# A change to a kernel

A Trainium2 kernel in raw Bass. Each change is traced through the code before it is run; then its result is given, and at the end why.

## The inputs

From the reference program:

~~~python
kernel_name = 'mk_flamingo_gated_d1_seqx_r4_f1fa02'
~~~

The reference program's inputs, by name, type and shape:

~~~text
x: float32 [4, 512, 512]
ctx_2048: float32 [4, 512, 512]
g_xattn: float32 [1]
g_ffn: float32 [1]
L0_xattn_ln_w: float32 [512]
L0_xattn_ln_b: float32 [512]
L0_xattn_wq: float32 [2048, 512]
L0_xattn_wq_scale: float32 []
L0_xattn_q_in_scale: float32 [512]
L0_xattn_wqx: float32 [2048, 512]
L0_xattn_wqx_scale: float32 []
L0_xattn_qx_in_scale: float32 [512]
L0_xattn_wk: float32 [1024, 512]
L0_xattn_wk_scale: float32 []
L0_xattn_k_in_scale: float32 [512]
L0_xattn_wv: float32 [1024, 512]
L0_xattn_wv_scale: float32 []
L0_xattn_v_in_scale: float32 [512]
L0_xattn_w_kv_x: float32 [2048, 512]
L0_xattn_qln_w: float32 [128]
L0_xattn_qln_b: float32 [128]
L0_xattn_kln_w: float32 [128]
L0_xattn_kln_b: float32 [128]
L0_xattn_qxln_w: float32 [128]
L0_xattn_qxln_b: float32 [128]
L0_xattn_kxln_w: float32 [128]
L0_xattn_kxln_b: float32 [128]
L0_xattn_wproj: float32 [512, 4096]
L0_xattn_proj_w_scale: float32 []
L0_xattn_proj_in_scale: float32 []
L0_xattn_proj_smooth: float32 [4096]
L0_ffn_w_gate_up: float32 [4096, 512]
L0_ffn_w_down: float32 [512, 2048]
~~~

## The kernel

This version passes the check below. Parts that the changes do not touch are left out, as marked.

~~~python
from contextlib import ExitStack
import concourse.bass as bass
from concourse import mybir
ALU = mybir.AluOpType
ACT = mybir.ActivationFunctionType
AX = mybir.AxisListType.X
F32 = mybir.dt.float32
F16 = mybir.dt.float16
BF16 = mybir.dt.bfloat16
U16 = mybir.dt.uint16
RMAX = bass.bass_isa.ReduceOp.max
EPS = 1e-5
MAGIC = 12582912.0
NB, S, DM, D, NG = 4, 512, 512, 128, 8
NT = NB * 4
NIT = NB * NG
SLOTS = 16
NSLOT = NIT * SLOTS
NHC = NIT * 4
VSCALE = 2.0 ** -14
PSCALE = 2.0 ** 11
HEAD_VEC = [0, 0, 1, 1, 2, 3]
HEAD_ORDER = [0, 4, 1, 5, 2, 3]
RATIO_OF = [0, 0, 1, 1, 2, 3]
FIRST, PAST = -26, NSLOT + 20
PVLAG = 9
PVS = ((0,), (1, 2), (3,), ())
GEMM_AT = 9
TILES = ((0, 0), (0, 1), (1, 0), (1, 1), (2, 0), (2, 1), (3, 0), (3, 1))
HEADS_AT = (10, 12, 14, 16, 18, 22)
FACTORS_AT = 6
TILE_LOAD = (-8, -4, -3, -1, -13, -12)
RAMP_LOAD = (-27, -26, -25, -20, -20, -19)
W0_AT = -22
PREP = {"mean": 2, "near": 3, "far": 4, "hi": 5, "lo": 6}
KV_AT = {"spread": 3, "whole": 4, "fac": 5}
KV_PREP = {"part": 2, "mid": 6, "hi": 7, "lo": 8}
STORE_W = 10
POOL_HI = 2
ACT_NORM = 2 * 4
WG_AT, CAT_AT, X2_AT = (444, 490), (474, 498), 507
RAMP = -4
OUT_AT = {"clip": 17, "field": 18, "step": 19, "add": 20, "sub": (21, 23), "store": 26}
JOBS_FROM, TERN_FROM = 92, 309
SCALE_AT = {"sum": 303, "whole": 308, "fac": 309}
FLAG_AT = {"sum": 306, "whole": 324, "fac": 325}
X_AT = {
    "load": (1, 2, 3, 4),
    "stats": (6, 8, 9, 10),
    "rstd": (10,),
    "norm": (13, 14, 15, 16),
    "turn": (19, 24, 35, 51),
    "ctx": (62, 63, 64, 65),
    "quant": tuple(range(62, 102)),
    "bound": (70, 72, 74, 76),
    "cxp": (82,),
    "cxs": (83,),
    "cxw": (84,),
    "cxf": (85,),
    "mid": (90, 92, 94, 96),
    "parts": (104, 104, 104, 104),
}
EARLY = (0, 8, 16, 24, 31)
SPLIT = (23, 29)
COLS = [(0, 256, 0), (256, 512, 1), (512, 640, 2), (640, 768, 3)]
def tiles_at(n, step=0):
    it, j = divmod(n - GEMM_AT + 2 * SLOTS, SLOTS)
    return [(it, *TILES[j // 2])] if j % 2 == step and 0 <= it < NIT else []
def heads_at(n):
    out = []
    for o in range(6):
        it, j = divmod(n - HEADS_AT[o] + SLOTS, SLOTS)
        if j == 0 and 0 <= it < NIT:
            out.append((it, o))
    return out
def place_of(it, t):
    return it * 6 + (t if it < 2 else (t + 2) % 6)
def load_slot(it, t):
    return RAMP_LOAD[t] if it == 1 else (it - 2) * SLOTS + TILE_LOAD[t]
def tiles_of(n, after):
    return [(it, t) for it in range(1, NG) for t in (4, 5, 0, 1, 2, 3) if load_slot(it, t) == n - after]
def prep_at(n, what):
    return [(it, t) for it, t in tiles_of(n, PREP[what]) if t < 4]
def kv_prep_at(n, what):
    return [(it, t) for it, t in tiles_of(n, KV_PREP[what]) if t >= 4]
def kv_at(n, what):
    return [it for it in range(1, NG) if n == load_slot(it, 4) + KV_AT[what]]
def x_steps(n, what):
    b, at = divmod(n, NG * SLOTS)
    if not 0 <= b < NB - 1:
        return []
    return [(b + 1, t) for t, when in enumerate(X_AT[what]) if when == at]
def out_at(n):
    hc, t = divmod(n - PVLAG, 4)
    return [hc] if 0 <= hc < NHC and t == 2 else []
def pairs_at(n, when):
    pair, j = divmod(n - when, 8)
    return [pair] if j == 0 and 0 <= pair < NHC // 2 else []
def stored(pairs, i):
    return 16 * ((pairs - i + 2) // 3)
SUMS = [("sum", "wgu", j, j) for j in range(32)] + [("sum", "wd", j, 32 + j) for j in range(16)]
SPLITS = [("split", "wp", j, j) for j in range(32)]
JOBS = [t for i in range(16) for t in SUMS[3 * i:3 * i + 3] + SPLITS[2 * i:2 * i + 2]]
JOBS += [("scale", None, 0, 0)]
JOBS += [("tern", "wgu", j, j) for j in range(32)] + [("tern", "wd", j, 32 + j) for j in range(16)]
K0 = 6 * NG
LAST_SPLIT = max(m for m, job in enumerate(JOBS) if job[0] == "split")
LAST_SUM = max(m for m, job in enumerate(JOBS) if job[0] == "sum")
def job_slots():
    scale = JOBS.index(("scale", None, 0, 0))
    at = {JOBS_FROM + m * 8 // 3: m for m in range(scale)}
    at.update({TERN_FROM + (m - scale) * 8 // 3: m for m in range(scale, len(JOBS))})
    at[JOBS_FROM - 4] = -1
    return at
JOB_AT = job_slots()
def job_tables():
    value, before = {}, {}
    count = {}
    store, summed = {}, {}
    def up(name, m):
        count[name] = count.get(name, 0) + (16 if name.startswith(("l_st", "raw")) else 1)
        value[name, m] = count[name]
    for k in range(K0):
        up(f"raw_ld{k % 3}", k)
    for m, (what, _, _, _) in enumerate(JOBS):
        i = (K0 + m) % 2
        before[m] = (store.get(i), summed.get(i))
        if what != "scale":
            up(f"raw_ld{i}", K0 + m)
        if what == "sum":
            up("l_sum", m)
        elif what == "tern":
            up("l_t1", m)
            up("l_t2", m)
            up(f"l_st{i}", m)
            store[i] = m
        elif what == "split":
            for name in ("l_hi", "l_lo", f"l_st{i}", "l_ab"):
                up(name, m)
            store[i] = summed[i] = m
    return value, before
JV, JB = job_tables()
def wait_b_n(q, tiles):
    q.wait_ge("b_n", min(tiles, ACT_NORM))
    q.wait_ge("b_na", tiles - ACT_NORM)
def ring_tables():
    order = []
    for n in range(FIRST, PAST):
        now = [("AB"[half], it * 4 + tt) for it, tt, half in tiles_at(n)]
        now += [("T", it * 6 + o) for it, o in heads_at(n)]
        now += [("X", 4 * b + kt) for b, kt in x_steps(n, "turn")]
        now += [("W", it) for it in kv_at(n, "whole")] + [("C", b) for b, _ in x_steps(n, "cxw")]
        now += [("S", 0)] * (n == SCALE_AT["whole"]) + [("F", 0)] * (n == FLAG_AT["whole"])
        order += [(n, use) for use in now]
    bank, older = {}, {}
    last = {k: ("X0", 0) for k in range(4)}
    long, short = [5, 6, 0, 1, 2, 3], [7]
    for n, use in order:
        if n >= RAMP:
            long = [k for k in long if k >= 5]
        turn = long if use[0] in "AB" else short
        k = turn.pop(0)
        turn.append(k)
        bank[use] = k
        if k in last:
            older[use] = last[k]
        last[k] = use
    return bank, older, [last[k] for k in range(4)]
BANK, OLDER, RAMP_LAST = ring_tables()
def xy_value(b, kt, v):
    return v * 4 + kt + 1 if b == 0 else 16 * b + 4 * kt + v + 1
def xq_value(b, v):
    return v + 1 if b == 0 else 4 + 8 * (b - 1) + 2 * v + 2
class Queue:
    def __init__(self, engine, name, sems):
        self.e, self.name, self.sems = engine, name, sems
        self.passed, self.links = {}, 0
    def wait_ge(self, sem, value):
        if value > self.passed.get(sem, 0):
            self.passed[sem] = value
            self.e.wait_ge(self.sems[sem], value)
    def done(self, instruction):
        self.links += 1
        instruction.then_inc(self.sems[self.name], 1)
        self.e.wait_ge(self.sems[self.name], self.links)
SEMS = (
    "const x_ld ctx_ld w_ld0 w_ld1 raw_ld0 raw_ld1 raw_ld2 w_st0 w_st1 cat_st0 cat_st1 cat_st2 l_st0 l_st1 "
    "wg_ld wd_ld wpl_ld cat_ld0 cat_ld1 x2_ld0 x2_ld1 o_st0 o_st1 "
    "pre_v pre_p pre_a pre_h pre_r pre_f pre_w const_ready x_mv x_rs x_n x_tr xy x_w x_q "
    "cx_pt cxp cxs cxw cxf cx_md cx_hi cx_lo wxp wxs wxw wxf wx_pt wm wc w_hi w_dn gf "
    "ga gb vh vx_lo a_st b_st a_rs b_rs a_n b_n b_na hd_tr y32 hd_hi hd_lo "
    "scores mx exp rc sc hi lo tr0 tr1 tr2 tr3 pv o_y o_c o_w o_q "
    "l_sum l_r l_ar l_sc l_t1 l_t2 l_hi l_lo l_ab l_fr l_fa flag "
    "id_b pj x1 f_mv f_rs h1b h1_tr h1t gu sl hh hx h2m hq m3 h2_tr hqt dn fin "
    "pe_own dve_own act_own pool_own sp_own"
).split()
def flamingo(nc, x, ctx, w4, wkv, lnp, insc, hln, smooth, scal, wp, wgu, wd, ident, out):
    ws = nc.dram_tensor("ws", (NG, 128, 8192), F16, kind="Internal").ap()
    catd = nc.dram_tensor("catd", (NB, 128, 32, S), F16, kind="Internal").ap()
    wpld = nc.dram_tensor("wpld", (128, 32, 512), F16, kind="Internal").ap()
    wgt = nc.dram_tensor("wgt", (128, 32, 512), BF16, kind="Internal").ap()
    wdt = nc.dram_tensor("wdt", (128, 16, 512), BF16, kind="Internal").ap()
    with ExitStack() as top:
        psum = top.enter_context(nc.psum_tensor("psum", [128, 8, 512], F32))
        def sbt(stack, name, shape, dt):
            return stack.enter_context(nc.sbuf_tensor(name, shape, dt))
        c = lambda name, shape, dt=F32: sbt(top, name, shape, dt)
        idf = c("idf", [128, 128])
        ones, spread = c("ones", [128, 128]), c("spread", [128, 128])
        lnp_s, hln_s = c("lnp_s", [128, 8]), c("hln_s", [128, 4, 2])
        smo_s, scal_s = c("smo_s", [128, 32]), c("scal_s", [128, 8])
        ratio = c("ratio", [128, 4, 6])
        ysc, ybi = c("ysc", [128, 4, 4]), c("ybi", [128, 4, 4])
        eps6, mhalf = [c(f"eps6_{i}", [128, 6]) for i in range(4)], c("mhalf", [128, 8])
        hw, hb = c("hw", [128, 4]), c("hb", [128, 4])
        aco = c("aco", [128, 32])
        tg, cproj = c("tg", [128, 2]), c("cproj", [128, 1])
        wsum = c("wsum", [128, 48])
        wsc = c("wsc", [128, 8])
        wmean, magic = c("wmean", [128, 3, 5]), c("magic", [128, 1])
        wbt = c("wbt", [128, 2, 8192], F16)
        xqt = c("xqt", [128, 2, 4, 2048], BF16)
        wps = c("wps", [128, 32, 512], F16)
        cmx, wmx = c("cmx", [128, 4, 2]), c("wmx", [128, 8, 4])
        cfa, wfa = c("cfa", [128, 4]), c("wfa", [128, 8])
        kfac = [c(f"kfac{i}", [128, 4]) for i in range(4)]
        cpt = c("cpt", [128, 4])
        lsum, flag = c("lsum", [128, 35]), c("flag", [128, 1], mybir.dt.int32)
        raw = [c(f"raw{i}", [128, 768]) for i in range(3)]
        phase_a = ExitStack()
        a = lambda name, shape, dt=F32: sbt(phase_a, name, shape, dt)
        wb = [wbt[:, i, 0:6144].rearrange("p (h k n) -> p h k n", h=2, k=4) for i in range(2)]
        wkvb = [wbt[:, i, 6144:8192].rearrange("p (h k n) -> p h k n", h=2, k=4) for i in range(2)]
        xq = [xqt[:, i] for i in range(2)]
        ctxh = a("ctxh", [128, 2, 4, 512], F16)
        xt = a("xt", [128, 4, 512])
        xst, xmv, xr = a("xst", [128, 4, 6]), a("xmv", [128, 4, 2]), a("xr", [128, 4, 4])
        xh = [a(f"xh{i}", [128, 4, 6, 128]) for i in range(2)]
        ast, bst = [a(f"ast{i}", [128, 2, 6]) for i in range(2)], [a(f"bst{i}", [128, 6]) for i in range(2)]
        ars, brs = [a(f"ars{i}", [128, 2, 4]) for i in range(2)], [a(f"brs{i}", [128, 2, 2]) for i in range(2)]
        y32 = [a(f"y32_{i}", [128, 512]) for i in range(2)]
        qk = [a(f"qk{i}", [128, 6, 2, 512], F16) for i in range(2)]
        first = qk[1][:, 0, 0, :].bitcast(F32)
        cm, rcm, cv, cv2, hf, hm2, root, hr2 = (first[:, 8 * i:8 * i + 4] for i in range(8))
        ha, hm = first[:, 64:72], first[:, 72:80]
        insc_s = first[:, 96:112].rearrange("p (a b) -> p a b", a=4)
        rins = first[:, 80:96].rearrange("p (a b) -> p a b", a=4)
        vv = [a(f"vv{i}", [128, 4, 2, 2, 128], F16) for i in range(3)]
        pp = [a(f"pp{i}", [128, 2, 512], F16) for i in range(4)]
        pt = [a(f"pt{i}", [128, 2, 4, 512], F16) for i in range(2)]
        nmx = a("nmx", [128, 8])
        psm, prs = a("psm", [128, 8]), a("prs", [128, 8])
        cc, xtmp = a("cc", [128, 1024], BF16), a("xtmp", [128, 1024], BF16)
        cy = [a(f"cy{i}", [128, 1024], BF16) for i in range(3)]
        phase_a.close()
        phase_b = ExitStack()
        bb = lambda name, shape, dt=F32: sbt(phase_b, name, shape, dt)
        x1 = [bb(f"x1_{i}", [128, 512]) for i in range(3)]
        h1 = bb("h1", [128, 512])
        h1b = bb("h1b", [128, 512], BF16)
        idb = bb("idb", [128, 128], BF16)
        h1t = [bb(f"h1t{i}", [128, 4, 128], BF16) for i in range(2)]
        fst, fmv, frs = bb("fst", [128, 6]), bb("fmv", [128, 2]), bb("frs", [128, 8])
        am, am2 = [bb(f"am{i}", [128, 4]) for i in range(3)], [bb(f"am2_{i}", [128, 8]) for i in range(3)]
        sl = [bb(f"sl{i}", [128, 512]) for i in range(2)]
        fo = [bb(f"fo{i}", [128, 512]) for i in range(2)]
        wpl = bb("wpl", [128, 32, 512], F16)
        wds = bb("wds", [128, 16, 512], BF16)
        hh = bb("hh", [128, 2048])
        hq = bb("hq", [128, 2048], BF16)
        hqt = [bb(f"hqt{i}", [128, 16, 128], BF16) for i in range(2)]
        phase_b.close()
        wgs = xqt[:].rearrange("p a b c -> p (a b c)").rearrange("p (k n) -> p k n", k=4)
        cat = [wbt[:, i, :].rearrange("p (k n) -> p k n", k=32) for i in range(2)]
        xr2 = [raw[i][:, 0:512] for i in range(2)]
        late_src = {"wgu": wgu, "wd": wd, "wp": wp}
        SB = lambda n: psum[:, n % 4, :]
        OB = psum[:, 4, :]
        PJ = lambda T: psum[:, 2 if T == 1 else 0, :]
        TR = psum[:, 1, :].bitcast(BF16)
        DN = psum[:, 2, :]
        AB = [(psum[:, 3, :], psum[:, 4, :]), (psum[:, 5, :], psum[:, 6, :])]
        TR2 = psum[:, 7, :].bitcast(BF16)
        WBANK = lambda it: psum[:, BANK["W", it] if it else 4, 0:128]
        CBANK = lambda b: psum[:, BANK["C", b] if b else 4, 128:256]
        XBANK = lambda b, kt: psum[:, BANK["X", 4 * b + kt], :] if b > 0 else psum[:, kt, :]
        def out_place(hc):
            it, s = divmod(hc, 4)
            b, g = divmod(it, NG)
            return it, s, b, s // 2 * 16 + g * 2 + s % 2
        def pt_part(n):
            return pt[n // 4 % 2][:].rearrange("p u t s -> p (u t) s")[:, :, n % 4 * 128:(n % 4 + 1) * 128]
        s = {name: top.enter_context(nc.semaphore("s_" + name)) for name in SEMS}
        def attention_over(q):
            wait_b_n(q, NIT * 4)
            for name, value in (("pv", NHC), ("o_q", NHC), ("lo", NSLOT), ("hi", NSLOT), ("exp", NSLOT),
                                ("vx_lo", NIT * 4), ("hd_lo", NIT * 6), ("a_n", NIT * 4),
                                ("x_q", xq_value(NB - 1, 3)),
                                ("tr0", NSLOT * 4), ("tr1", NSLOT * 4), ("tr2", NSLOT * 4), ("tr3", NSLOT * 4),
                                ("cat_st0", stored(NHC // 2, 0)), ("cat_st1", stored(NHC // 2, 1)),
                                ("cat_st2", stored(NHC // 2, 2))):
                q.wait_ge(name, value)
        def weights_over(q):
            q.wait_ge("gb", NIT * 4)
            q.wait_ge("cx_lo", NB * 4)
            q.wait_ge("l_ab", JV["l_ab", LAST_SPLIT])
            for m in (len(JOBS) - 2, len(JOBS) - 1):
                q.wait_ge(f"l_st{(K0 + m) % 2}", JV[f"l_st{(K0 + m) % 2}", m])
        def sp_program(handle):
            q = Queue(handle, "sp_own", s)
            e = q.e
            def load_x(b, t):
                q.wait_ge("cx_lo", 4 * b)
                e.dma_start(xt[:, t, :], x[b * S + t * 128:b * S + (t + 1) * 128, :]).then_inc(s["x_ld"], 16)
            def load_ctx(b, kt):
                q.wait_ge("x_tr", 4 * b + 4)
                e.dma_start(xt[:, kt, :], ctx[b][:, kt, :]).then_inc(s["ctx_ld"], 16)
            def load_raw(it, t):
                k = place_of(it, t)
                q.wait_ge("w_dn", k - 2)
                src = wkv[it][:, (t - 4) * 512:(t - 3) * 512] if t >= 4 else w4[it][:, t * 768:(t + 1) * 768]
                e.dma_start(raw[k % 3][:, 0:src.shape[1]], src).then_inc(s[f"raw_ld{k % 3}"], 16)
            def store_w(it, k):
                cols = slice(k * 1024, (k + 1) * 1024)
                q.wait_ge("w_dn", it * 6 + 6)
                e.dma_start(ws[it][:, cols], wbt[:, it % 2, cols]).then_inc(s[f"w_st{it % 2}"], 16)
            def load_w(it, k):
                cols = slice(k * 1024, (k + 1) * 1024)
                q.wait_ge("gb", (it - 1) * 4)
                q.wait_ge(f"w_st{it % 2}", 128 * (NG // 2))
                e.dma_start(wbt[:, it % 2, cols], ws[it % NG][:, cols]).then_inc(s[f"w_ld{it % 2}"], 16)
            def turn(n):
                q.wait_ge("hi", n + 1)
                q.wait_ge("lo", n + 1)
                q.wait_ge("pv", n // 4 - 1)
                e.dma_start_transpose(pt_part(n), pp[n % 4][:].rearrange("p u t -> p (u t)")).then_inc(s[f"tr{n % 4}"], 16)
            def load_job(m):
                what, src, j, _ = JOBS[m]
                if what == "scale":
                    return
                k = K0 + m
                if m < 2:
# ... lines 343 to 350 left out
            def store_job(m):
                what, src, j, _ = JOBS[m]
                i = (K0 + m) % 2
                if what == "tern":
                    q.wait_ge("l_t2", JV["l_t2", m])
                    dst = wgt if src == "wgu" else wdt
                    e.dma_start(dst[:, j, :], raw[i][:, 512:768].bitcast(BF16)).then_inc(s[f"l_st{i}"], 16)
                elif what == "split":
                    q.wait_ge("l_lo", JV["l_lo", m])
                    e.dma_start(wpld[:, j], raw[i][:, 512:768].bitcast(F16)).then_inc(s[f"l_st{i}"], 16)
            def load_cat(u):
                b, h = divmod(u, 2)
                if u >= 2:
                    q.wait_ge("pj", 2 * (u - 2) + 2)
                for i in range(3):
                    q.wait_ge(f"cat_st{i}", stored((b + 1) * NG * 2, i))
                e.dma_start(cat[u % 2][:], catd[b][:, :, h * 256:(h + 1) * 256]).then_inc(s[f"cat_ld{u % 2}"], 16)
            def load_cat_part(u, k):
                q.wait_ge("gb", (NIT - 1 + u) * 4)
                for i in range(3):
                    q.wait_ge(f"cat_st{i}", stored(NG * 2, i))
                e.dma_start(cat[u][:, 4 * k:4 * k + 4, :], catd[0][:, 4 * k:4 * k + 4, u * 256:(u + 1) * 256]).then_inc(
                    s[f"cat_ld{u}"], 16)
            def load_x2(T):
                q.wait_ge("x1", T - 1)
                e.dma_start(xr2[T % 2], x[T * 128:(T + 1) * 128, :]).then_inc(s[f"x2_ld{T % 2}"], 16)
            def load_wg(c):
                q.wait_ge("gb", (NIT - NG * (c < 8)) * 4)
                for m in (len(JOBS) - 2, len(JOBS) - 1):
                    q.wait_ge(f"l_st{(K0 + m) % 2}", JV[f"l_st{(K0 + m) % 2}", m])
                e.dma_start(wgs[:, c // 4, c % 4 * 1024:(c % 4 + 1) * 1024].rearrange("p (c n) -> p c n", c=2),
                            wgt[:, 2 * c:2 * c + 2, :]).then_inc(s["wg_ld"], 16)
# ... lines 383 to 394 left out
            for n in range(FIRST, PAST):
                if 0 <= n - 3 < NSLOT:
                    turn(n - 3)
                nw, j = divmod(n + 7 + 2 * SLOTS, SLOTS)
                if j < 8 and NG <= nw < NIT:
                    load_w(nw, j)
# ... lines 401 to 407 left out
                for k in range(8):
                    it, at = divmod(n - STORE_W - k + 2 * SLOTS, SLOTS)
                    if at == 0 and 0 <= it < NG:
                        store_w(it, k)
# ... lines 412 to 446 left out
        def pe_program(handle):
# ... lines 448 to 467 left out
            def free_bank(use):
                if use in OLDER:
                    read(*OLDER[use])
            def w_whole(it):
                if it:
                    free_bank(("W", it))
                else:
                    q.wait_ge("cxf", 1)
                q.wait_ge("wxs", it + 1)
                e.matmul(WBANK(it), ones[:], spread[:], start=True, stop=True).then_inc(s["wxw"], 1)
            def c_whole(b):
                if b:
                    free_bank(("C", b))
                q.wait_ge("cxs", b + 1)
                e.matmul(CBANK(b), ones[:], spread[:], start=True, stop=True).then_inc(s["cxw"], 1)
            def scale_whole():
                free_bank(("S", 0))
                q.wait_ge("l_r", 1)
                e.matmul(psum[:, BANK["S", 0], 0:2], ones[:], wsc[:, 0:2], start=True, stop=True).then_inc(s["l_ar"], 1)
            def flag_whole():
                free_bank(("F", 0))
                q.wait_ge("l_fr", 1)
                e.matmul(psum[:, BANK["F", 0], 0:1], ones[:], lsum[:, 32:33], start=True,
                         stop=True).then_inc(s["l_fa"], 1)
            def x_turn(b, kt):
                bank = XBANK(b, kt)
                if b > 0:
                    free_bank(("X", 4 * b + kt))
                q.wait_ge("const", 96)
                for t in range(4):
                    q.wait_ge("x_n", 4 * b + t + 1)
                    ins = e.transpose(bank[:, t * 128:(t + 1) * 128], xt[:, t, kt * 128:(kt + 1) * 128], idf[:])
                ins.then_inc(s["x_tr"], 1)
# ... lines 501 to 535 left out
            def head(it, o):
                j, n = HEAD_ORDER[o], it * 6 + o
                free_bank(("T", n))
                bank = psum[:, BANK["T", n], :]
                if j < 4:
                    q.wait_ge("a_n", it * 4 + 4)
                else:
                    wait_b_n(q, it * 4 + 4)
                for tt in range(4):
                    ins = e.transpose(bank[:, tt * 128:(tt + 1) * 128], xh[it % 2][:, tt, j, :], idf[:])
                ins.then_inc(s["hd_tr"], 1)
            def scores(n):
                it, sl_ = divmod(n, SLOTS)
                att, h, st = sl_ // 8, sl_ // 4 % 2, sl_ % 4
                i, jq, jk = it % 2, att * 2 + h, 4 + att
                q.wait_ge("hd_lo", it * 6 + max(HEAD_ORDER.index(jq), HEAD_ORDER.index(jk)) + 1)
                q.wait_ge("lo", n - 3)
                if n < 4:
                    read(*RAMP_LAST[n])
                ss = slice(st * 128, (st + 1) * 128)
                for k, (u, w) in enumerate(((0, 0), (0, 1), (1, 0))):
                    ins = e.matmul(SB(n), qk[i][:, jq, u, ss], qk[i][:, jk, w, :], start=k == 0, stop=k == 2)
                ins.then_inc(s["scores"], 1)
            def pv(hc, t):
                it, att = hc // 4, hc % 4 // 2
                if t == 0:
                    for k in range(4):
                        q.wait_ge(f"tr{k}", 16 * (hc + 1))
                    q.wait_ge("vx_lo", it * 4 + 4)
                    q.wait_ge("o_y", hc)
                src, v = pt[hc % 2], vv[it % 3]
                for k, (u, w) in enumerate(((0, 0), (0, 1), (1, 0))):
                    ins = e.matmul(OB, v[:, t, u, att, :], src[:, w, t, :], start=t == 0 and k == 0, stop=t == 3 and k == 2)
                if t == 3:
                    ins.then_inc(s["pv"], 1)
            flag_value = []
            def project(T, k0, k1):
# ... lines 573 to 584 left out
                if k1 < 32:
                    return
                with e.If(flag_value[0] != 0):
                    e.wait_ge(s["wpl_ld"], 16)
# ... lines 589 to 591 left out
            def turn_h1(T):
                q.wait_ge("id_b", 1)
                q.wait_ge("h1b", T + 1)
                q.wait_ge("h1t", T)
                for kt in range(4):
                    ins = e.transpose(TR[:, kt * 128:(kt + 1) * 128], h1b[:, kt * 128:(kt + 1) * 128], idb[:])
                ins.then_inc(s["h1_tr"], 1)
            def gate_up(T, k):
                n = T * 4 + k
                pa, pu = AB[n % 2]
                q.wait_ge("h1t", T + 1)
                q.wait_ge("wg_ld", 256)
                q.wait_ge("hh", n - 1)
                for dst, c0 in ((pa, k * 512), (pu, 2048 + k * 512)):
                    for kt in range(4):
                        ins = e.matmul(dst, h1t[T % 2][:, kt, :], wgs[:, kt, c0:c0 + 512], start=kt == 0, stop=kt == 3)
                ins.then_inc(s["gu"], 1)
            def turn_h2(T, half_):
                n = T * 2 + half_
                q.wait_ge("hq", n + 1)
                q.wait_ge("hqt", n)
                for k in range(8):
                    c0 = half_ * 1024 + k * 128
                    ins = e.transpose(TR2[:, k * 128:(k + 1) * 128], hq[:, c0:c0 + 128], idb[:])
                ins.then_inc(s["h2_tr"], 1)
            def down(T):
                q.wait_ge("hqt", T * 2 + 2)
                q.wait_ge("wd_ld", 16)
                q.wait_ge("fin", T)
                q.wait_ge("x1", 2)
                for k in range(16):
                    ins = e.matmul(DN, hqt[T % 2][:, k, :], wds[:, k, :], start=k == 0, stop=k == 15)
                ins.then_inc(s["dn"], 1)
# ... lines 625 to 685 left out
        def dve_program(handle):
            q = Queue(handle, "dve_own", s)
            e = q.e
            def factor(bank, whole, fac, kind, n):
                q.wait_ge(kind + "w", n + 1)
                q.done(e.tensor_reduce(whole, bank, AX, ALU.max))
                q.done(e.tensor_scalar(whole, whole, 1e-30, None, ALU.max))
                q.done(e.reciprocal(fac, whole))
                e.tensor_scalar(fac, fac, 1024.0, None, ALU.mult).then_inc(s[kind + "f"], 1)
            def ctx_part(b, kt):
                q.wait_ge("ctx_ld", 64 * (b + 1))
                q.wait_ge("cxp", b)
                e.tensor_reduce(cpt[:, kt:kt + 1], xt[:, kt, :], AX, ALU.max,
                                apply_absolute_value=True).then_inc(s["cx_pt"], 1)
            def ctx_max(b):
                q.wait_ge("cx_pt", 4 * b + 4)
                e.tensor_reduce(cmx[:, b, 0:1], cpt[:], AX, ALU.max, apply_absolute_value=True).then_inc(s["cxp"], 1)
            def ctx_factor(b):
                factor(CBANK(b), cmx[:, b, 1:2], cfa[:, b:b + 1], "cx", b)
            def ctx_lo(b, kt):
                q.wait_ge("cx_hi", 4 * b + kt + 1)
                e.tensor_tensor(ctxh[:, 1, kt, :], xt[:, kt, :], ctxh[:, 0, kt, :], ALU.subtract).then_inc(s["cx_lo"], 1)
            def head_sums(it, t):
                k = place_of(it, t)
                r, h = raw[k % 3], 2 if t >= 4 else 5
                src = r[:, 0:512].rearrange("p (k n) -> p k n", k=2)[:, :, 0:128] if t >= 4 else \
                    r[:, 0:640].rearrange("p (k n) -> p k n", k=5)
                q.wait_ge(f"raw_ld{k % 3}", JV[f"raw_ld{k % 3}", k])
                q.wait_ge("wc", k - 2)
                return e.tensor_reduce(wmean[:, k % 3, 0:h], src, AX, ALU.add)
            def head_means(it, t):
                k = place_of(it, t)
                q.done(head_sums(it, t))
                e.scalar_tensor_tensor(wmean[:, k % 3, :], wmean[:, k % 3, :], -1.0 / D, ratio[:, t, 0:5],
                                       ALU.mult, ALU.mult).then_inc(s["wm"], 1)
            def kv_part(it, t):
                head_sums(it, t).then_inc(s["wx_pt"], 1)
                last = e.tensor_reduce(wmx[:, it, t - 2:t - 1], raw[place_of(it, t) % 3][:, 0:512], AX, ALU.max,
                                       apply_absolute_value=True)
                if t == 5:
                    q.done(last)
                    e.tensor_tensor(wmx[:, it, 0:1], wmx[:, it, 2:3], wmx[:, it, 3:4], ALU.max).then_inc(s["wxp"], 1)
            def kv_factor(it):
                k = place_of(it, 4) % 3
                factor(WBANK(it), wmx[:, it, 1:2], wfa[:, it:it + 1], "wx", it)
                q.wait_ge("wxf", it + 1)
                q.wait_ge("wx_pt", 2 * it + 2)
                e.tensor_scalar(wmean[:, k:k + 2, 0:2], wmean[:, k:k + 2, 0:2], -1.0 / D, wfa[:, it:it + 1],
                                ALU.mult, ALU.mult).then_inc(s["wm"], 2)
            def x_stats(b, t):
                if t == 0:
                    q.wait_ge("x_ld", 64 * (b + 1))
                q.wait_ge("x_rs", b)
                q.done(e.bn_stats(xst[:, t, :], xt[:, t, :]))
                e.bn_aggr(xmv[:, t, :], xst[:, t, :]).then_inc(s["x_mv"], 1)
            def x_norm(b, t):
                q.wait_ge("x_rs", b + 1)
                e.tensor_scalar(xt[:, t, :], xt[:, t, :], xmv[:, t, 0:1], xr[:, t, 3:4],
                                ALU.subtract, ALU.mult).then_inc(s["x_n"], 1)
            def to_e4m3(src, tmp, dst):
                q.done(e.tensor_scalar(src, src, 448.0, -448.0, ALU.min, ALU.max))
                q.done(e.tensor_scalar(tmp.bitcast(U16), src.bitcast(U16), 0x7F80, None, ALU.bitwise_and))
                q.done(e.tensor_scalar(tmp, tmp, 24.0, 0.375, ALU.mult, ALU.max))
                q.done(e.tensor_tensor(src, src, tmp, ALU.add))
                return e.tensor_tensor(dst, src, tmp, ALU.subtract)
            def x_quant(b, k):
                part, step = divmod(k, 5)
# ... lines 753 to 769 left out
            def x_quant_first(v):
                q.wait_ge("xy", xy_value(0, 3, v))
                src = xq[0][:, v, :]
                tmp = pt[0][:, 0].rearrange("p t s -> p (t s)").bitcast(BF16)
                to_e4m3(src, tmp, src.bitcast(F16)).then_inc(s["x_q"], 1)
            def v_lo(it, tt):
                n, ix = it * 4 + tt, it % 3
                bank = psum[:, BANK["B", n], :]
                q.wait_ge("vh", n + 1)
                e.scalar_tensor_tensor(vv[ix][:, tt, 1], bank.rearrange("p (a b) -> p a b", a=2)[:, :, 128:256], VSCALE,
                                       vv[ix][:, tt, 0], ALU.mult, ALU.subtract).then_inc(s["vx_lo"], 1)
            def stats_a(it, tt):
                n = it * 4 + tt
                q.wait_ge("ga", n + 1)
                q.wait_ge("a_rs", n - 1)
                bank = psum[:, BANK["A", n], :].rearrange("p (a h i) -> p a i h", a=2, h=2)
                e.bn_stats(ast[n % 2][:, 0, :], bank[:, 0])
                e.bn_stats(ast[n % 2][:, 1, :], bank[:, 1]).then_inc(s["a_st"], 1)
            def stats_b(it, tt):
                n = it * 4 + tt
                q.wait_ge("gb", n + 1)
                q.wait_ge("b_rs", n - 1)
                bank = psum[:, BANK["B", n], :].rearrange("p (h i) -> p i h", h=2)
                e.bn_stats(bst[n % 2][:], bank[:, 0:128, :]).then_inc(s["b_st"], 1)
            def norm_a(it, tt):
                n = it * 4 + tt
                q.wait_ge("a_rs", n + 1)
                q.wait_ge("hd_tr", (it - 1) * 6)
                e.tensor_tensor(xh[it % 2][:, tt, 0:4, :], psum[:, BANK["A", n], :].rearrange("p (h i) -> p h i", h=4),
                                ars[n % 2][:, 1, :].unsqueeze(2).broadcast_to([128, 4, 128]),
                                ALU.mult).then_inc(s["a_n"], 1)
            def norm_b(it, tt):
                n = it * 4 + tt
                q.wait_ge("vh", n + 1)
                q.wait_ge("b_rs", n + 1)
                q.wait_ge("hd_tr", (it - 1) * 6)
                e.tensor_tensor(xh[it % 2][:, tt, 4:6, :],
                                psum[:, BANK["B", n], :].rearrange("p (h i) -> p h i", h=2)[:, :, 0:128],
                                brs[n % 2][:, 1, :].unsqueeze(2).broadcast_to([128, 2, 128]),
                                ALU.mult).then_inc(s["b_n"], 1)
            def row_max(n):
                q.wait_ge("scores", n + 1)
                q.wait_ge("exp", n - 7)
                e.tensor_reduce(nmx[:, n % 8:n % 8 + 1], SB(n), AX, ALU.max, negate=True).then_inc(s["mx"], 1)
            def recip(n):
                k = slice(n % 8, n % 8 + 1)
                q.wait_ge("exp", n + 1)
                e.reciprocal(psm[:, k], psm[:, k]).then_inc(s["rc"], 1)
            def lo(n):
                k = n % 4
                q.wait_ge("hi", n + 1)
                e.scalar_tensor_tensor(pp[k][:, 1, :], SB(n), prs[:, n % 8:n % 8 + 1], pp[k][:, 0, :],
                                       ALU.mult, ALU.subtract).then_inc(s["lo"], 1)
            def out_step(pair, step):
                y, tmp = cy[pair % 3][:], cc[:]
                q.wait_ge("o_c", pair + 1)
                q.wait_ge("o_w", 3 * pair + step)
                if step == 0:
                    q.wait_ge("o_q", 2 * pair)
                    ins = e.tensor_scalar(tmp.bitcast(U16), y.bitcast(U16), 0x7F80, None, ALU.bitwise_and)
                elif step == 1:
                    ins = e.tensor_scalar(tmp, tmp, 24.0, 0.375, ALU.mult, ALU.max)
                else:
                    ins = e.tensor_tensor(y, y, tmp, ALU.add)
                ins.then_inc(s["o_w"], 1)
            def job(m):
                if JOBS[m][0] != "tern":
                    return
                i = (K0 + m) % 2
                f, ob = raw[i][:, 0:512], raw[i][:, 512:768].bitcast(BF16)[:, 0:512]
                stored, summed = JB[m]
                q.wait_ge("l_t1", JV["l_t1", m])
                q.wait_ge(f"l_st{i}", JV[f"l_st{i}", stored])
                q.wait_ge("l_ab", JV["l_ab", summed])
                q.done(e.tensor_scalar(ob, f, MAGIC, 1.0, ALU.subtract, ALU.min))
                e.tensor_scalar(ob, ob, -1.0, None, ALU.max).then_inc(s["l_t2"], 1)
            def weight_sums():
                q.wait_ge("l_sum", JV["l_sum", LAST_SUM])
                q.done(e.tensor_reduce(wsc[:, 0:1], wsum[:, 0:32], AX, ALU.add))
                e.tensor_reduce(wsc[:, 1:2], wsum[:, 32:48], AX, ALU.add).then_inc(s["l_r"], 1)
            def weight_scales():
                q.wait_ge("l_ar", 1)
                for k, size in ((4, 4096 * 512), (5, 2048 * 512)):
                    q.done(e.tensor_scalar(wsc[:, k:k + 1], psum[:, BANK["S", 0], k - 4:k - 3], 1.0 / size, EPS, ALU.mult, ALU.max))
                e.reciprocal(wsc[:, 6:8], wsc[:, 4:6]).then_inc(s["l_sc"], 1)
            def low_sum():
                q.wait_ge("l_ab", JV["l_ab", LAST_SPLIT])
                e.tensor_reduce(lsum[:, 32:33], lsum[:, 0:32], AX, ALU.add).then_inc(s["l_fr"], 1)
            def low_flag():
                q.wait_ge("l_fa", 1)
                e.tensor_scalar(flag[:], psum[:, BANK["F", 0], 0:1], 0.0, None, ALU.not_equal).then_inc(s["flag"], 1)
# ... lines 861 to 909 left out
            def finish(T):
                q.wait_ge("dn", T + 1)
                q.wait_ge("m3", T + 1)
                q.wait_ge(f"o_st{T % 2}", 16 * (T // 2))
                e.scalar_tensor_tensor(fo[T % 2][:], DN, am2[T % 3][:, 3:4], x1[T % 3][:],
                                       ALU.mult, ALU.add).then_inc(s["fin"], 1)
# ... lines 916 to 974 left out
            def norms(n):
                for it, tt, half in tiles_at(n):
                    if half == 0:
                        norm_a(it, tt)
                    elif it * 4 + tt < ACT_NORM:
                        norm_b(it, tt)
                        v_lo(it, tt)
                    else:
                        v_lo(it, tt)
            def stats(n):
                for it, tt, half in tiles_at(n):
                    if half == 0:
                        stats_a(it, tt)
                    else:
                        stats_b(it, tt)
# ... lines 990 to 1053 left out
            def x_turned(b, kt, v):
                q.wait_ge("x_tr", 4 * b + kt + 1)
                q.wait_ge("const_ready", 1)
                if b >= 2 and kt == 0:
                    q.wait_ge("gb", (b - 1) * NG * 4)
                e.activation(xq[b % 2][:, v, kt * 512:(kt + 1) * 512], XBANK(b, kt), ACT.Identity,
                             bias=ybi[:, v, kt:kt + 1], scale=ysc[:, v, kt:kt + 1]).then_inc(s["xy"], 1)
            def w_mid(it, kt, first, last):
                k = place_of(it, kt)
                q.wait_ge("wm", k + 1)
                for h in range(first, last):
                    cols = raw[k % 3][:, h * 128:(h + 1) * 128]
                    if h < 5:
                        ins = e.activation(cols, cols, ACT.Identity, bias=wmean[:, k % 3, h:h + 1], scale=ratio[:, kt, h:h + 1])
                    else:
                        ins = e.activation(cols, cols, ACT.Copy, scale=ratio[:, kt, h:h + 1])
                if last == 6:
                    ins.then_inc(s["wc"], 1)
            def w_hi(it, kt):
                k, i = place_of(it, kt), it % 2
                q.wait_ge("wc", k + 1)
                q.wait_ge("gb", (it - 1) * 4)
                q.wait_ge(f"w_st{i}", 128 * (it // 2))
                e.activation(wb[i][:, 0, kt, :], raw[k % 3][:], ACT.Copy).then_inc(s["w_hi"], 1)
            def kv_mid(it, t):
                k = place_of(it, t)
                q.wait_ge("wm", k + 1)
                r = raw[k % 3][:, 0:512].rearrange("p (k n) -> p k n", k=2)
                for kt in range(2):
                    e.activation(r[:, kt, 0:128], r[:, kt, 0:128], ACT.Identity, bias=wmean[:, k % 3, kt:kt + 1],
                                 scale=wfa[:, it:it + 1])
                e.activation(r[:, :, 128:256], r[:, :, 128:256], ACT.Copy, scale=wfa[:, it:it + 1]).then_inc(s["wc"], 1)
            def kv_hi(it, t):
                k, i = place_of(it, t), it % 2
                q.wait_ge("wc", k + 1)
                q.wait_ge("gb", (it - 1) * 4)
                q.wait_ge(f"w_st{i}", 128 * (it // 2))
                e.activation(wkvb[i][:, 0, 2 * t - 8:2 * t - 6], raw[k % 3][:, 0:512].rearrange("p (k n) -> p k n", k=2),
                             ACT.Copy).then_inc(s["w_hi"], 1)
            def ctx_mid(b, kt):
                q.wait_ge("cxf", b + 1)
                e.activation(xt[:, kt, :], xt[:, kt, :], ACT.Copy, scale=cfa[:, b:b + 1]).then_inc(s["cx_md"], 1)
            def ctx_hi(b, kt):
                q.wait_ge("cx_md", 4 * b + kt + 1)
                q.wait_ge("gb", b * NG * 4)
                e.activation(ctxh[:, 0, kt, :], xt[:, kt, :], ACT.Copy).then_inc(s["cx_hi"], 1)
            def v_hi(it, tt):
                n, ix = it * 4 + tt, it % 3
                bank = psum[:, BANK["B", n], :]
                q.wait_ge("b_st", n + 1)
                q.wait_ge("pv", 4 * (it - 3) + 4)
                e.activation(vv[ix][:, tt, 0], bank.rearrange("p (a b) -> p a b", a=2)[:, :, 128:256], ACT.Copy,
                             scale=VSCALE).then_inc(s["vh"], 1)
            def norm_b(it, tt):
                n = it * 4 + tt
                q.wait_ge("vx_lo", n + 1)
                q.wait_ge("b_rs", n + 1)
                q.wait_ge("hd_tr", (it - 1) * 6)
                bank = psum[:, BANK["B", n], :]
                e.activation(xh[it % 2][:, tt, 4, :], bank[:, 0:128], ACT.Copy, scale=brs[n % 2][:, 1, 0:1])
                e.activation(xh[it % 2][:, tt, 5, :], bank[:, 256:384], ACT.Copy,
                             scale=brs[n % 2][:, 1, 1:2]).then_inc(s["b_na"], 1)
            def head_y(it, o):
                n = it * 6 + o
                vec = HEAD_VEC[HEAD_ORDER[o]]
                q.wait_ge("hd_tr", n + 1)
                q.wait_ge("hd_lo", n - 1)
                e.activation(y32[n % 2][:], psum[:, BANK["T", n], :], ACT.Identity, bias=hb[:, vec:vec + 1],
                             scale=hw[:, vec:vec + 1]).then_inc(s["y32"], 1)
            def exps(n):
                k = slice(n % 8, n % 8 + 1)
                q.wait_ge("mx", n + 1)
                q.wait_ge("sc", n - 7)
                e.activation(SB(n), SB(n), ACT.Exp, bias=nmx[:, k], accum_out=psm[:, k]).then_inc(s["exp"], 1)
            def scale(n):
                k = slice(n % 8, n % 8 + 1)
                q.wait_ge("rc", n + 1)
                q.wait_ge("lo", n - 7)
                e.activation(prs[:, k], psm[:, k], ACT.Copy, scale=PSCALE).then_inc(s["sc"], 1)
            def hi(n):
                q.wait_ge("sc", n + 1)
                q.wait_ge(f"tr{n % 4}", 16 * (n // 4))
                e.activation(pp[n % 4][:, 0, :], SB(n), ACT.Copy, scale=prs[:, n % 8:n % 8 + 1]).then_inc(s["hi"], 1)
            def o_out(hc):
                it, k, _, ft = out_place(hc)
                q.wait_ge("pv", hc + 1)
                q.wait_ge(f"cat_st{hc // 2 % 3}", 16 * (hc // 6))
                f = kfac[it % 4][:, k:k + 1] if k >= 2 else aco[:, ft:ft + 1]
                q.wait_ge("gf", it + 1)
                e.activation(cy[hc // 2 % 3][:, hc % 2 * 512:(hc % 2 + 1) * 512], OB, ACT.Copy,
                             scale=f).then_inc(s["o_y"], 1)
            def job_hi(m):
                j, i = JOBS[m][2], (K0 + m) % 2
                q.wait_ge(f"raw_ld{i}", JV[f"raw_ld{i}", K0 + m])
                e.activation(wps[:, j, :], raw[i][:, 0:512], ACT.Copy).then_inc(s["l_hi"], 1)
# ... lines 1149 to 1234 left out
            def copy_h1(T):
                q.wait_ge("h1_tr", T + 1)
                q.wait_ge("gu", (T - 2) * 4 + 4)
                e.activation(h1t[T % 2][:].rearrange("p k t -> p (k t)"), TR[:, 0:512], ACT.Copy).then_inc(s["h1t"], 1)
            def silu(T, k):
                n = T * 4 + k
                q.wait_ge("gu", n + 1)
                q.wait_ge("hh", n - 1)
                e.activation(sl[n % 2][:], AB[n % 2][0], ACT.Silu, scale=am[T % 3][:, 2:3]).then_inc(s["sl"], 1)
            def copy_h2(T, half_):
                n = T * 2 + half_
                q.wait_ge("h2_tr", n + 1)
                if n == 0:
                    attention_over(q)
                q.wait_ge("dn", T - 1)
                e.activation(hqt[T % 2][:, half_ * 8:(half_ + 1) * 8, :].rearrange("p k t -> p (k t)"), TR2,
                             ACT.Copy).then_inc(s["hqt"], 1)
# ... lines 1252 to 1264 left out
        def pool_program(handle):
            q = Queue(handle, "pool_own", s)
            e = q.e
            def w_spread(it):
                q.wait_ge("wxp", it + 1)
                q.wait_ge("wxw", it)
                q.wait_ge("cxw", 1)
                e.tensor_scalar(spread[:], idf[:], wmx[:, it, 0:1], 1.0, ALU.mult, ALU.mult).then_inc(s["wxs"], 1)
            def c_spread(b):
                q.wait_ge("cxp", b + 1)
                q.wait_ge("cxw", b)
                if b:
                    q.wait_ge("wxw", NG)
                e.tensor_scalar(spread[:], idf[:], cmx[:, b, 0:1], 1.0, ALU.mult, ALU.mult).then_inc(s["cxs"], 1)
            def group_factors(it):
                b, g = divmod(it, NG)
                f = kfac[it % 4]
                q.wait_ge("cxf", b + 1)
                q.wait_ge("wxf", g + 1)
                q.wait_ge("o_y", (it - 3) * 4)
                e.tensor_scalar(f[:, 0:1], cmx[:, b, 1:2], wmx[:, g, 1:2], 2.0 ** -20, ALU.mult, ALU.mult)
                q.done(e.tensor_scalar(f[:, 1:2], cfa[:, b:b + 1], wfa[:, g:g + 1], 1.0, ALU.mult, ALU.mult))
                e.tensor_scalar(eps6[it % 4][:, 5:6], f[:, 1:2], f[:, 1:2], EPS * D, ALU.mult, ALU.mult)
                e.tensor_scalar(f[:, 2:4], aco[:, 16 + 2 * g:18 + 2 * g], f[:, 0:1], 8.0,
                                ALU.mult, ALU.mult).then_inc(s["gf"], 1)
            def ctx_lo(b, kt):
                q.wait_ge("cx_hi", 4 * b + kt + 1)
                e.tensor_tensor(ctxh[:, 1, kt, :], xt[:, kt, :], ctxh[:, 0, kt, :], ALU.subtract).then_inc(s["cx_lo"], 1)
            def w_hi(it, kt):
                k, i = place_of(it, kt), it % 2
                q.wait_ge("wc", k + 1)
                q.wait_ge("gb", (it - 1) * 4)
                q.wait_ge(f"w_st{i}", 128 * (it // 2))
                e.tensor_scalar(wb[i][:, 0, kt, :], raw[k % 3][:], 1.0, 1.0, ALU.mult, ALU.mult).then_inc(s["w_hi"], 1)
            def kv_hi(it, t):
                k, i = place_of(it, t), it % 2
                q.wait_ge("wc", k + 1)
                q.wait_ge("gb", (it - 1) * 4)
                q.wait_ge(f"w_st{i}", 128 * (it // 2))
                e.tensor_scalar(wkvb[i][:, 0, 2 * t - 8:2 * t - 6], raw[k % 3][:, 0:512].rearrange("p (k n) -> p k n", k=2),
                                1.0, 1.0, ALU.mult, ALU.mult).then_inc(s["w_hi"], 1)
            def w_lo(it, kt):
                k, i = place_of(it, kt), it % 2
                q.wait_ge("w_hi", k + 1)
                e.tensor_tensor(wb[i][:, 1, kt, :], raw[k % 3][:], wb[i][:, 0, kt, :], ALU.subtract).then_inc(s["w_dn"], 1)
            def kv_lo(it, t):
                k, i, h = place_of(it, t), it % 2, slice(2 * t - 8, 2 * t - 6)
                q.wait_ge("w_hi", k + 1)
                e.tensor_tensor(wkvb[i][:, 1, h], raw[k % 3][:, 0:512].rearrange("p (k n) -> p k n", k=2),
                                wkvb[i][:, 0, h], ALU.subtract).then_inc(s["w_dn"], 1)
# ... lines 1315 to 1327 left out
            def rstd_a(it, tt):
                n = it * 4 + tt
                rs = ars[n % 2]
                q.wait_ge("a_st", n + 1)
                q.wait_ge("a_n", n - 1)
                q.wait_ge("gf", it + 1)
                q.done(e.tensor_tensor(rs[:, 0, :].rearrange("p (a h) -> p a h", h=2),
                                       ast[n % 2][:].rearrange("p a (h k) -> p a h k", k=3)[:, :, :, 2],
                                       eps6[it % 4][:, 0:4].rearrange("p (a h) -> p a h", h=2), ALU.add))
                e.tensor_tensor(rs[:, 1, :], rs[:, 0, :], mhalf[:, 0:4], ALU.pow).then_inc(s["a_rs"], 1)
            def rstd_b(it, tt):
                n = it * 4 + tt
                rs = brs[n % 2]
                q.wait_ge("b_st", n + 1)
                wait_b_n(q, n - 1)
                q.wait_ge("gf", it + 1)
                q.done(e.tensor_tensor(rs[:, 0, :], bst[n % 2][:].rearrange("p (h k) -> p h k", k=3)[:, :, 2],
                                       eps6[it % 4][:, 4:6], ALU.add))
                e.tensor_tensor(rs[:, 1, :], rs[:, 0, :], mhalf[:, 0:2], ALU.pow).then_inc(s["b_rs"], 1)
            def head_hi(it, o):
                j, n = HEAD_ORDER[o], it * 6 + o
                q.wait_ge("y32", n + 1)
                q.wait_ge("scores", (it - 1) * SLOTS)
                e.tensor_scalar(qk[it % 2][:, j, 0, :], y32[n % 2][:], 1.0, 1.0, ALU.mult,
                                ALU.mult).then_inc(s["hd_hi"], 1)
            def head_lo(it, o):
                j, n = HEAD_ORDER[o], it * 6 + o
                q.wait_ge("hd_hi", n + 1)
                e.tensor_tensor(qk[it % 2][:, j, 1, :], y32[n % 2][:], qk[it % 2][:, j, 0, :],
                                ALU.subtract).then_inc(s["hd_lo"], 1)
            def out_clip(pair):
                y = cy[pair % 3][:]
                q.wait_ge("o_y", 2 * pair + 2)
                e.tensor_scalar(y, y, 448.0, -448.0, ALU.min, ALU.max).then_inc(s["o_c"], 1)
            def out_sub(hc):
                half_ = slice(hc % 2 * 512, (hc % 2 + 1) * 512)
                y, tmp = cy[hc // 2 % 3][:, half_], cc[:, half_]
                q.wait_ge("o_w", hc // 2 * 3 + 3)
                e.tensor_tensor(y.bitcast(F16), y, tmp, ALU.subtract).then_inc(s["o_q"], 1)
            def job(m):
                what, _, j, _ = JOBS[m]
                i = (K0 + m) % 2
                f, o = raw[i][:, 0:512], raw[i][:, 512:768]
                if what == "split":
                    stored, summed = JB[m]
                    q.wait_ge("l_hi", JV["l_hi", m])
                    if stored is not None:
                        q.wait_ge(f"l_st{i}", JV[f"l_st{i}", stored])
                        q.wait_ge("l_ab", JV["l_ab", summed])
                    e.tensor_tensor(o.bitcast(F16)[:, 0:512], f, wps[:, j, :], ALU.subtract).then_inc(s["l_lo"], 1)
# ... lines 1378 to 1394 left out
            for n in range(FIRST, PAST):
                ph, j = divmod(n, SLOTS)
                for it, tt, half in tiles_at(n - 1):
                    if half == 0:
# ... lines 1399 to 1443 left out
def layout(i):
    import numpy as np
    get = lambda k: np.asarray(i[k])
    L = lambda k: get("L0_xattn_" + k)
# ... lines 1448 to 1472 left out
    }
    return {k: np.ascontiguousarray(v) for k, v in out.items()}
def kernel(**inputs):
    import concourse.bacc as _bacc
    from concourse.bass_utils import run_bass_kernel_spmd as _run
    arrays = {f"in_{k}": v for k, v in layout(inputs).items()}
    nc = _bacc.Bacc("TRN2", target_bir_lowering=False, num_devices=1, dynamic_dma_scratch_size=1024)
    args = [nc.dram_tensor(k, v.shape, mybir.dt.from_np(v.dtype), kind="ExternalInput").ap()
            for k, v in arrays.items()]
    out = nc.dram_tensor("out_0", (NB * S, DM), F32, kind="ExternalOutput").ap()
    flamingo(nc, *args, out)
    r = _run(nc, [arrays], core_ids=[0])
    return r.results[0]["out_0"].reshape(NB, S, DM)
~~~

## The check

Each version is built for the chip and then run in the instruction-level simulator with its race detector on. The run must end, and the outputs must be finite and agree with the reference within bounds. A version can fail by a data race, a semaphore race, a deadlock, NaN or inf, wrong values, a read of memory that it has not written, or a refusal by the build. The simulator fills memory that was never written with NaN and refuses most reads of bytes that still belong to an earlier tile. The race detector takes semaphore waits and drains, with what follows from them, as order. Queue order serves between TensorE's matmuls and transposes, except in the row-tile case below; on another engine it does not order a compute instruction's write after an earlier compute instruction's read, whatever the distance. It also counts as data races, when nothing orders them, two engines on one PSUM bank and 32-partition quadrant, reads included; two matmuls from different row tiles of one tiling mode into one bank and quadrant; and two Pool instructions in which different Q7 cores both read or both write the same 16 partitions, the cores being counted from each operand's start partition. A wait on an engine's compute instruction covers its earlier compute instructions. Most reads of SBUF or PSUM bytes last written under another tensor's name are refused, padding included.

## Change 1, to the kernel above

~~~diff
--- before.py
+++ after.py
@@ -30,7 +30,8 @@
 HEADS_AT = (10, 12, 14, 16, 18, 22)
 FACTORS_AT = 6
 TILE_LOAD = (-8, -4, -3, -1, -13, -12)
-RAMP_LOAD = (-27, -26, -25, -20, -20, -19)
+RAMP_LOAD = (-27, -26, -25, -16, -14, -13)
+FIRST_LOADS = {1: RAMP_LOAD, 2: (-4, 0, 1, 2, -8, -7), 3: (9, 12, 13, 15, 5, 6)}
 W0_AT = -22
 PREP = {"mean": 2, "near": 3, "far": 4, "hi": 5, "lo": 6}
 KV_AT = {"spread": 3, "whole": 4, "fac": 5}
@@ -76,7 +77,7 @@
 def place_of(it, t):
     return it * 6 + (t if it < 2 else (t + 2) % 6)
 def load_slot(it, t):
-    return RAMP_LOAD[t] if it == 1 else (it - 2) * SLOTS + TILE_LOAD[t]
+    return FIRST_LOADS[it][t] if it in FIRST_LOADS else (it - 2) * SLOTS + TILE_LOAD[t]
 def tiles_of(n, after):
     return [(it, t) for it in range(1, NG) for t in (4, 5, 0, 1, 2, 3) if load_slot(it, t) == n - after]
 def prep_at(n, what):
~~~

### Trace

1. Hunk by hunk.
   - `RAMP_LOAD` moves tiles t=3,4,5 of it=1 from -20,-20,-19 to -16,-14,-13.
   - `FIRST_LOADS` gives it=2 and it=3 their own slots.
   - `load_slot` reads that table, and so moves `PREP`, `KV_PREP` and `KV_AT` work on `raw`, `wmean`, `spread`, `wbt`, the `W` bank, and semaphores `raw_ld*`, `wm`, `wc`, `w_hi`, `w_dn`, `wxs/wxw/wxf`.
   - `ring_tables` is recomputed. No new operand or byte appears.

2. Do loads stay in place order? Places 6..11 load at -27,-26,-25,-16,-14,-13. Places 12..17 (t=4,5,0,1,2,3) load at -8,-7,-4,0,1,2. Places 18..23 load at 5,6,9,12,13,15. Place 24 loads at 19. The order is strictly increasing, so `JV` values still match.

3. Do the counters stay in order? `kv_factor` adds 2 to `wm` at load+5: -9, -3, 10. The preceding `head_means` are (1,3) at -14 and (2,3) at 4; the following ones are (2,0) at -2 and (3,0) at 11. `wc`: place 9 at -12, 10 and 11 at -8 and -7, 12 and 13 at -2 and -1, 14 at 0, 15 at 4. `w_dn`: -10,-6,-5,0,1,2,6,7,8, then 13,14,15. All are ordered.

4. Could `w_hi` counts cross where Pool and ACT may share the work? Hi of place 11 is at -6, of place 12 at -1. Place 12 needs `wc` 13 from an ACT mid at -2, behind ACT's -6. If place 11 is on Pool, `w_spread(2)` at -5 follows it, and its `wxs` leads through `wxw` and `wxf` to `wm` and `wc`. Either way an order exists.

5. Can SP's stalls close a cycle? `q.wait_ge("w_dn", k - 2)`: place 13 at SP slot -7 wants w_dn 11, which Pool gives at -6. Place 18 at slot 5 wants 16, given at slot 6. Place 21 at 12 wants 19, given at 13. `store_w(1,0)` at -6 wants 12, given at -5. Those Pool steps use tiles loaded earlier. Turns are near too: hi(4), about slot 6, wants turn(0), issued at SP slot 3. The stalls cost time and form no cycle in the printed lines.

6. Does reuse of `wb`/`wkvb` hold? The it=2 hi waits `gb` 4 and `w_st0` 128; the it=3 hi waits `gb` 8 and `w_st1` 128. The waits themselves carry the order. `wmean` reuse is held by `wc >= k-2`, and `raw` by `w_dn >= k-2`.

7. Does it=1 weight preparation reach its gemm? A tile (1,0) is at -7 and B at -5. w_lo(1,3) is at -10, kv_lo(1,5) at -5. If A waited for w_dn 12, Pool's `rstd_a` at -6 would block its own kv_lo at -5: a deadlock. gemm is left out. `W0_AT = -22` lies after the first A tile at -23, so A for it=0 apparently runs before the kv weights; `place_of` puts kv last for it<2. That favours separate waits.

8. `group_factors(1)` waits `wxf` 2, now produced by DVE at -9. Its slot is unseen; `FACTORS_AT` 6 suggests -10. The Pool loop opens with `tiles_at(n - 1)`, apparently rstd, so DVE's norm before kv_factor would be fed. kv_factor needs wxw (PE -10) and wxs (Pool -11), both earlier. No cycle is shown.

9. Bank 7 is the whole short ring. Uses: W1 at -10, T0 at -6, T1 at -4, W2 at -4, T2 at -2, later T5 at 6, W3 at 9, T6 at 10. W2 now shares slot -4 with a head; W formerly stood at -16, -9 and 7, never with one. `ring_tables` lists heads before W, so `OLDER` of W2 is T1. If PE issues heads first, `read` waits for ACT's read of T1, which needs only earlier work, and kv_factor(2) at -3 proceeds. If PE issued w_whole first, it would wait for a transpose behind it. That PE loop is left out; the table's order presumably mirrors it.

10. Is `spread` rewritten safely? `w_spread` waits `wxw` it and `cxw` 1, and `c_spread(1)` waits `wxw` NG. Closed.

11. Weighing: printed waits guard every buffer whatever the slot, so a data race or wrong value is unlikely. The real exposure is deadlock, from the slot -4 tie or the unseen gemm wait. The riskiest access is W2's matmul into bank 7 after T1, held by `free_bank(("W", it))` when heads are issued first. The forecast is a pass, with deadlock as the alternative.

Verdict before the run: it passes the check (chance of passing: 66 in 100).

### Result

The version passed the check. It also gave the right result on a Trainium2 chip.

## Why change 1 passed

A near version failed with a data race:

~~~text
RaceCondition: Single-core race (core 0)
WRITE(raw1) without proper synchronization with prior op READ(raw1) which is Pool instruction #82, but this WRITE is only synchronized with Pool instructions through #81. The current op is SDMA packets on HWDGE queue of SP (qSPDynamicHW) engines 0,1,2,3,4,5,6,7,8,9,10,11,12,13,14,15 (#45 on engine 0).
Prior Instruction I-30709 :  PL TensorTensor out=[dt.float16@wbt_set+7680:[[16384, 128], [1, 512]]] in=[dt.float32@raw1_set:[[768, 128], [1, 512]], dt.float16@wbt_set+6656:[[16384, 128], [1, 512]]] op=AluOpType.subtract  update:S[s_w_dn]++1
[cut]
~~~

From that version to this one:

~~~diff
--- before.py
+++ after.py
@@ -32,5 +32,5 @@
 TILE_LOAD = (-8, -4, -3, -1, -13, -12)
 RAMP_LOAD = (-27, -26, -25, -16, -14, -13)
-NEXT_LOAD = (-5, 0, 1, 2, -8, -7)
+FIRST_LOADS = {1: RAMP_LOAD, 2: (-4, 0, 1, 2, -8, -7), 3: (9, 12, 13, 15, 5, 6)}
 W0_AT = -22
 PREP = {"mean": 2, "near": 3, "far": 4, "hi": 5, "lo": 6}
@@ -78,5 +78,5 @@
     return it * 6 + (t if it < 2 else (t + 2) % 6)
 def load_slot(it, t):
-    return (RAMP_LOAD, NEXT_LOAD)[it - 1][t] if it <= 2 else (it - 2) * SLOTS + TILE_LOAD[t]
+    return FIRST_LOADS[it][t] if it in FIRST_LOADS else (it - 2) * SLOTS + TILE_LOAD[t]
 def tiles_of(n, after):
     return [(it, t) for it in range(1, NG) for t in (4, 5, 0, 1, 2, 3) if load_slot(it, t) == n - after]
~~~

`load_raw` guards a `raw` buffer only by a count: `q.wait_ge("w_dn", k - 2)`. That count stands for place k-3 only if Pool issues its `w_dn` increments in place order. With `KV_PREP` "lo" 8 and `PREP` "lo" 6, for it >= 2 (it,0) must therefore load more than two slots after (it,5), unless Pool is known to issue `kv_lo` first inside a slot.

Here (2,5), place 13, loads at -7 and `kv_lo` runs at 1; (2,0), place 14, loads at -4 and `w_lo` runs at 2. For it=3 the slots are 14 and 15. Value 14 of `w_dn` thus includes place 13's read of raw1, and place 16, also raw1, waits for 14.

`NEXT_LOAD` put (2,0) at -5, so both subtractions fell in slot 1. The message fits the swapped order. Its instruction reads raw1 and wbt+6656 and writes wbt+7680, which is `kv_lo(2, 5)`. It is Pool #82, while the overwriting DMA is covered only through #81. That DMA is likely the load of place 16, and #81 likely `w_lo(2, 0)`, which had supplied the fourteenth increment.

The meaning of the count comes from the code; that the missing order is a race comes from the message.

The trace in hindsight. The forecast was right. Step 3 decided it: its `w_dn` list, with places 12, 13, 14 at 0, 1, 2, recounts correctly and is what keeps raw1 safe.

Step 11 is false: "printed waits guard every buffer whatever the slot". `w_dn` is a bare count, and moving (2,0) from -4 to -5 alone ties `w_lo(2, 0)` with `kv_lo(2, 5)` in slot 1. So its ranking of deadlock as "The real exposure" missed the one-slot margin that step 3 had measured.

Steps 4, 5, 7, 8 and 9 rested partly on left-out Pool, PE, ACT or gemm lines or on guessed slots. The pass settles that neither the slot -4 tie of W2 with T1 nor the it=1 gemm wait deadlocks.

To carry over. When load slots are moved in a kernel whose buffer reuse waits on a shared count, recompute the slot of every increment and check that they stay strictly in place order, ties included, where two kinds of tile have different delays (here 8 and 6).
